# A change to a kernel

A Trainium2 kernel in Tile. Each change is traced through the code before it is run; then its result is given, and at the end why.

## The reference

~~~python
import numpy as np
import jax
import jax.numpy as jnp
def _softmax(x, axis=-1):
    return jax.nn.softmax(x, axis=axis)
def _gelu(x):
    return jax.nn.gelu(x, approximate=True)
def _silu(x):
    return jax.nn.silu(x)
def _sigmoid(x):
    return jax.nn.sigmoid(x)
def _layernorm(x, axis=-1, eps=1e-05):
    m = jnp.mean(x, axis=axis, keepdims=True)
    v = jnp.var(x, axis=axis, keepdims=True)
    return (x - m) / jnp.sqrt(v + eps)
def _scatter_add(tgt, idx, src, axis=0):
    return tgt.at[idx].add(src)
def _segment_sum(src, seg, n):
    return jax.ops.segment_sum(src, seg, n)
kernel_name = 'mk_cond_resid_d2_seqx_r2_4a87ed'
def setup_inputs(seed: int=0):
    np.random.seed(seed)
    _w = jnp.asarray
    def _rec_inputs():
        import jax
        import jax.numpy as jnp
        _rk = jax.random.key(seed)
        x = -0.000125 + 0.9999 * jax.random.normal(jax.random.fold_in(_rk, 1), (4, 1024, 512), jnp.float32)
        _lenS = 1024 - jax.random.randint(jax.random.fold_in(_rk, 7), (4,), 0, max(1, 1024 // 4) + 1, jnp.int32)
        _lenS2 = 1024 - jax.random.randint(jax.random.fold_in(_rk, 8), (4,), 0, max(1, 1024 // 4) + 1, jnp.int32)
        cond_1024 = 0.00513981 + 1.0024 * jax.random.normal(jax.random.fold_in(_rk, 11), (4, 512), jnp.float32)
        return (x, cond_1024)
    x, cond_1024 = _rec_inputs()
    def _L0_cond_setup():
        import jax, jax.numpy as jnp
        import numpy as np
        IN_FEATURES = 512
        OUT_FEATURES = 512
        BATCH = 32
        SEQ = 512
        EPS = 1e-08
        key = jax.random.key(seed)
        k1, k2, k3 = jax.random.split(key, 3)
        Efou = jax.random.normal(k1, (BATCH, SEQ, IN_FEATURES), dtype=jnp.float32)
        y = jax.random.normal(k2, (BATCH, IN_FEATURES), dtype=jnp.float32)
        weight = jax.random.normal(k3, (IN_FEATURES, OUT_FEATURES), dtype=jnp.float32)
        return {'Efou': Efou, 'y': y, 'weight': weight}
    _L0_cond_all = _L0_cond_setup()
    _L0_cond_in = {k: v for k, v in _L0_cond_all.items() if k in ('weight',)}
    del _L0_cond_all
    def _L1_cond_setup():
        import jax, jax.numpy as jnp
        import numpy as np
        D, HS, HE, E, K = (512, 1024, 512, 8, 2)
        B, T = (4, 512)
        N_SHARED = 1
        key = jax.random.key(seed)
        ks = jax.random.split(key, 9)
        g = lambda k, shape, s: jax.random.normal(k, shape, jnp.float32) * s
        return {'x': g(ks[0], (B, T, D), 1.0), 't_emb': g(ks[1], (B, D), 1.0), 'router_W': g(ks[2], (2 * D, E), 0.01), 'router_bias': jnp.zeros((E,), jnp.float32), 'w1': g(ks[3], (D, HS), 0.02), 'w3': g(ks[4], (D, HS), 0.02), 'w2': g(ks[5], (HS, D), 0.02), 'W1e': g(ks[6], (E, D, HE), 0.02), 'W2e': g(ks[7], (E, HE, D), 0.02)}
    _L1_cond_all = _L1_cond_setup()
    _L1_cond_in = {k: v for k, v in _L1_cond_all.items() if k in ('router_W', 'router_bias', 'w1', 'w3', 'w2', 'W1e', 'W2e')}
    del _L1_cond_all
    return {'x': x, 'cond_1024': cond_1024, 'L0_cond_weight': _L0_cond_in['weight'], 'L1_cond_router_W': _L1_cond_in['router_W'], 'L1_cond_router_bias': _L1_cond_in['router_bias'], 'L1_cond_w1': _L1_cond_in['w1'], 'L1_cond_w3': _L1_cond_in['w3'], 'L1_cond_w2': _L1_cond_in['w2'], 'L1_cond_W1e': _L1_cond_in['W1e'], 'L1_cond_W2e': _L1_cond_in['W2e']}
def reference(x, cond_1024, L0_cond_weight, L1_cond_router_W, L1_cond_router_bias, L1_cond_w1, L1_cond_w3, L1_cond_w2, L1_cond_W1e, L1_cond_W2e):
    import jax
    import jax.numpy as jnp
    def _L0_cond_ref(Efou, y, weight):
        import jax, jax.numpy as jnp
        import numpy as np
        IN_FEATURES = 512
        OUT_FEATURES = 512
        BATCH = 32
        SEQ = 512
        EPS = 1e-08
        scale = 1.0 / np.sqrt(np.float32(weight.shape[0]))
        ys = y * scale
        d = jax.lax.rsqrt(jnp.einsum('bi,io->bo', ys * ys, weight * weight) + EPS)
        out = jnp.einsum('bsi,io->bso', Efou * ys[:, None, :], weight) * d[:, None, :]
        return out
    def _L1_cond_ref(x, t_emb, router_W, router_bias, w1, w3, w2, W1e, W2e):
        import jax, jax.numpy as jnp
        import numpy as np
        D, HS, HE, E, K = (512, 1024, 512, 8, 2)
        B, T = (4, 512)
        N_SHARED = 1
        Bb, Tt, C = x.shape
        xf = x.reshape(-1, C)
        tf = jnp.broadcast_to(t_emb[:, None, :], (Bb, Tt, C)).reshape(-1, C)
        N = xf.shape[0]
        shared = jax.nn.silu(xf @ w1) * (xf @ w3) @ w2
        s = jax.nn.sigmoid((jnp.concatenate([xf, tf], axis=-1) @ router_W).astype(jnp.float32))
        sel_scores = s + router_bias
        _, topk_idx = jax.lax.top_k(sel_scores, K)
        s_sel = jnp.take_along_axis(s, topk_idx, axis=1)
        denom = s_sel.sum(axis=1, keepdims=True)
        gates = jnp.where(denom > 1e-09, s_sel / (denom + 1e-09), 1.0 / K).astype(x.dtype)
        combine = jnp.zeros((N, E), x.dtype).at[jnp.arange(N)[:, None], topk_idx].add(gates)
        h = jax.nn.gelu(jnp.einsum('nc,ech->enh', xf, W1e), approximate=False)
        y = jnp.einsum('enh,ehc->enc', h, W2e)
        routed = jnp.einsum('ne,enc->nc', combine, y)
        return ((shared + routed) / (N_SHARED + K)).reshape(Bb, Tt, C)
    x = x + _L0_cond_ref(x, cond_1024, L0_cond_weight)
    x = x + _L1_cond_ref(x, cond_1024, L1_cond_router_W, L1_cond_router_bias, L1_cond_w1, L1_cond_w3, L1_cond_w2, L1_cond_W1e, L1_cond_W2e)
    return x
_drawn_inputs = setup_inputs
def setup_inputs(seed=0):
    import zlib
    import numpy as np
    out = dict(_drawn_inputs(seed))
    spreads = {'L1_cond_router_bias': (0.0, 0.769)}
    factors = {'L1_cond_router_W': 19.985}
    for name, (base, spread) in spreads.items():
        noise = np.random.default_rng([zlib.crc32(name.encode()), seed]).standard_normal(out[name].shape)
        drawn = base * np.exp(spread * noise) if base else spread * noise
        out[name] = jnp.asarray(drawn.astype(out[name].dtype))
    for name, factor in factors.items():
        out[name] = (out[name] * factor).astype(out[name].dtype)
    return out
~~~

## The kernel

This version passes the check below.

~~~python
import math
from contextlib import ExitStack
import concourse.bass as bass
import concourse.tile as tile
from concourse import mybir
from concourse._compat import with_exitstack
from concourse.bass import ds, ts
from concourse.masks import make_identity
FP = mybir.dt.float32
AF = mybir.ActivationFunctionType
ALU = mybir.AluOpType
AX = mybir.AxisListType
P = 128
TB = 512
EPS = 1e-8
DENOM_MIN = 1e-9
LOWEST = -3.0e38
@with_exitstack
def kernel_body(
    ctx: ExitStack,
    tc: tile.TileContext,
    x: bass.AP,
    cond: bass.AP,
    w0: bass.AP,
    router_w: bass.AP,
    router_bias: bass.AP,
    w1: bass.AP,
    w3: bass.AP,
    w2: bass.AP,
    w1e: bass.AP,
    w2e: bass.AP,
    out: bass.AP,
):
    nc = tc.nc
    B, S, D = x.shape
    HS = w1.shape[1]
    E, _, HE = w1e.shape
    KC = D // P
    NB = B * S // TB
    NS = TB // P
    BPB = S // TB
    NHALF = HS // HE
    HC = HE // P
    scale = 1.0 / math.sqrt(D)
    third = 1.0 / 3.0
    x_r = x.rearrange("b (c s p) d -> (b c) p s d", s=NS, p=P)
    out_r = out.rearrange("b (c s p) d -> (b c) p s d", s=NS, p=P)
    const = ctx.enter_context(tc.tile_pool(name="const", bufs=1))
    resid = ctx.enter_context(tc.tile_pool(name="resid", bufs=1))
    wpool = ctx.enter_context(tc.tile_pool(name="wpool", bufs=2))
    hpool = ctx.enter_context(tc.tile_pool(name="hpool", bufs=2))
    tmp = ctx.enter_context(tc.tile_pool(name="tmp", bufs=2))
    ps_a = ctx.enter_context(tc.tile_pool(name="ps_a", bufs=4, space=bass.MemoryType.PSUM))
    ps_b = ctx.enter_context(tc.tile_pool(name="ps_b", bufs=4, space=bass.MemoryType.PSUM))
    def bank_a(name):
        return ps_a.tile([P, TB], FP, tag="a", name=name)
    def bank_b(name):
        return ps_b.tile([P, TB], FP, tag="b", name=name)
    cond_sb = const.tile([B, D], FP, name="cond_sb")
    nc.sync.dma_start(out=cond_sb, in_=cond)
    w0_sb = wpool.tile([P, KC, D], FP, tag="w3", name="w0_sb")
    nc.sync.dma_start(out=w0_sb, in_=w0.rearrange("(k p) o -> p k o", p=P))
    rw_sb = const.tile([P, 2 * KC, E], FP, name="rw_sb")
    nc.sync.dma_start(out=rw_sb, in_=router_w.rearrange("(k p) e -> p k e", p=P))
    bias_sb = const.tile([P, E], FP, name="bias_sb")
    nc.sync.dma_start(out=bias_sb, in_=router_bias.partition_broadcast(P))
    acc, xT = [], []
    for blk in range(NB):
        a = resid.tile([P, NS, D], FP, tag=f"acc{blk}", name=f"acc{blk}")
        nc.gpsimd.dma_start(out=a, in_=x_r[blk])
        acc.append(a)
        xT.append(resid.tile([P, KC, TB], FP, tag=f"xT{blk}", name=f"xT{blk}"))
    def load_unit(u):
        wa = wpool.tile([P, KC, HE], FP, tag="wa", name=f"wa{u}")
        wb = wpool.tile([P, HC, D], FP, tag="wb", name=f"wb{u}")
        wg = None
        if u < NHALF:
            wg = wpool.tile([P, KC, HE], FP, tag="w3", name=f"wg{u}")
            cols = ts(u, HE)
            first, second = w1[:, cols], w2[cols, :]
            nc.sync.dma_start(out=wg, in_=w3[:, cols].rearrange("(k p) h -> p k h", p=P))
        else:
            first, second = w1e[u - NHALF], w2e[u - NHALF]
        nc.sync.dma_start(out=wa, in_=first.rearrange("(k p) h -> p k h", p=P))
        nc.sync.dma_start(out=wb, in_=second.rearrange("(k p) d -> p k d", p=P))
        return wa, wg, wb
    ident = const.tile([P, P], FP, name="ident")
    make_identity(nc, ident)
    falling = const.tile([P, NB * NS, E], FP, name="falling")
    for e in range(E):
        nc.gpsimd.memset(falling[:, :, e : e + 1], float(E - e))
    condT = const.tile([P, KC, B], FP, name="condT")
    ysT = const.tile([P, KC, B], FP, name="ysT")
    ys2 = const.tile([P, KC, B], FP, name="ys2")
    pc = bank_b("pc")
    for k in range(KC):
        nc.tensor.transpose(pc[:, ds(k * B, B)], cond_sb[:, ts(k, P)], ident[:B, :B])
    nc.vector.tensor_copy(condT, pc[:, : KC * B].rearrange("p (k b) -> p k b", b=B))
    nc.vector.tensor_scalar(ysT, condT, scale, None, ALU.mult)
    nc.vector.tensor_tensor(ys2, ysT, ysT, ALU.mult)
    w0sq = hpool.tile([P, KC, D], FP, tag="h", name="w0sq")
    nc.vector.tensor_tensor(w0sq, w0_sb, w0_sb, ALU.mult)
    pd = bank_b("pd")
    for oc in range(KC):
        for k in range(KC):
            nc.tensor.matmul(
                pd[:, ds(oc * B, B)],
                lhsT=w0sq[:, k, ts(oc, P)],
                rhs=ys2[:, k, :],
                start=(k == 0),
                stop=(k == KC - 1),
            )
    var = const.tile([P, KC * B], FP, name="var")
    dmod = const.tile([P, KC * B], FP, name="dmod")
    newt = const.tile([P, KC * B], FP, name="newt")
    nc.vector.tensor_scalar(var, pd[:, : KC * B], EPS, None, ALU.add)
    nc.scalar.activation(newt, var, AF.Sqrt)
    nc.vector.reciprocal(dmod, newt)
    nc.vector.tensor_tensor(newt, dmod, dmod, ALU.mult)
    nc.vector.tensor_tensor(newt, newt, var, ALU.mult)
    nc.vector.tensor_scalar(newt, newt, -0.5, 1.5, ALU.mult, ALU.add)
    nc.vector.tensor_tensor(dmod, dmod, newt, ALU.mult)
    condB = hpool.tile([P, KC, B, P], FP, tag="h", name="condB")
    for k in range(KC):
        nc.vector.tensor_copy(condB[:, k], condT[:, k, :].unsqueeze(2).to_broadcast([P, B, P]))
    pt = bank_b("pt")
    for b in range(B):
        for k in range(KC):
            nc.tensor.matmul(
                pt[:, ds(b * E, E)],
                lhsT=condB[:, k, b, :],
                rhs=rw_sb[:, KC + k, :],
                start=(k == 0),
                stop=(k == KC - 1),
            )
    t_logit = const.tile([P, B, E], FP, name="t_logit")
    nc.vector.tensor_copy(t_logit, pt[:, : B * E].rearrange("p (b e) -> p b e", e=E))
    score = const.tile([P, NB * NS, E], FP, name="score")
    def modulated(b):
        wm = hpool.tile([P, KC, D], FP, tag="h", name=f"wm{b}")
        for k in range(KC):
            nc.vector.tensor_scalar(wm[:, k, :], w0_sb[:, k, :], ysT[:, k, b : b + 1], None, ALU.mult)
        return wm
    def x_transpose(blk):
        for k in range(KC):
            pb = bank_b(f"pxt{blk}_{k}")
            for s in range(NS):
                nc.tensor.transpose(pb[:, ts(s, P)], acc[blk][:, s, ts(k, P)], ident)
            nc.scalar.copy(xT[blk][:, k, :], pb)
    def linear(blk, wm):
        b = blk // BPB
        pas = []
        for oc in range(KC):
            pa = bank_a(f"pl{blk}_{oc}")
            for k in range(KC):
                nc.tensor.matmul(
                    pa,
                    lhsT=wm[:, k, ts(oc, P)],
                    rhs=xT[blk][:, k, :],
                    start=(k == 0),
                    stop=(k == KC - 1),
                )
            pas.append(pa)
        for oc in range(KC):
            nc.vector.scalar_tensor_tensor(
                xT[blk][:, oc, :],
                pas[oc],
                dmod[:, ds(oc * B + b, 1)],
                xT[blk][:, oc, :],
                ALU.mult,
                ALU.add,
            )
    def route_and_turn(blk):
        b = blk // BPB
        pr = bank_b(f"pr{blk}")
        for s in range(NS):
            for k in range(KC):
                nc.tensor.matmul(
                    pr[:, ds(s * E, E)],
                    lhsT=xT[blk][:, k, ts(s, P)],
                    rhs=rw_sb[:, k, :],
                    start=(k == 0),
                    stop=(k == KC - 1),
                )
        logit = tmp.tile([P, NS, E], FP, tag="logit", name=f"logit{blk}")
        nc.vector.tensor_tensor(
            logit,
            pr[:, : NS * E].rearrange("p (s e) -> p s e", e=E),
            t_logit[:, b : b + 1, :].to_broadcast([P, NS, E]),
            ALU.add,
        )
        nc.scalar.activation(score[:, ts(blk, NS), :], logit, AF.Sigmoid)
        for s in range(NS):
            pb = bank_b(f"px1{blk}_{s}")
            for k in range(KC):
                nc.tensor.transpose(pb[:, ts(k, P)], xT[blk][:, k, ts(s, P)], ident)
            nc.scalar.copy(acc[blk][:, s, :], pb)
    units = [load_unit(0)]
    wm = modulated(0)
    x_transpose(0)
    for blk in range(NB):
        linear(blk, wm)
        if blk + 1 < NB:
            x_transpose(blk + 1)
            if (blk + 1) % BPB == 0:
                wm = modulated((blk + 1) // BPB)
        route_and_turn(blk)
    NT = NB * NS
    sel = const.tile([P, NT, E], FP, name="sel")
    hit = const.tile([P, NT, E], FP, name="hit")
    one = const.tile([P, NT, E], FP, name="one")
    two = const.tile([P, NT, E], FP, name="two")
    gate = const.tile([P, NT, E], FP, name="gate")
    top = const.tile([P, NT], FP, name="top")
    den = const.tile([P, NT], FP, name="den")
    live = const.tile([P, NT], FP, name="live")
    def wide(v):
        return v.unsqueeze(2).to_broadcast([P, NT, E])
    def pick(onehot):
        nc.vector.tensor_reduce(top, sel, AX.X, ALU.max)
        nc.vector.tensor_tensor(hit, sel, wide(top), ALU.is_equal)
        nc.vector.tensor_tensor(hit, hit, falling, ALU.mult)
        nc.vector.tensor_reduce(top, hit, AX.X, ALU.max)
        nc.vector.tensor_tensor(onehot, falling, wide(top), ALU.is_equal)
    def gates():
        nc.vector.tensor_tensor(
            sel, score, bias_sb.unsqueeze(1).to_broadcast([P, NT, E]), ALU.add
        )
        pick(one)
        nc.vector.scalar_tensor_tensor(sel, one, LOWEST, sel, ALU.mult, ALU.add)
        pick(two)
        nc.vector.tensor_tensor(one, one, two, ALU.add)
        nc.vector.tensor_tensor(two, one, score, ALU.mult)
        nc.vector.tensor_reduce(den, two, AX.X, ALU.add)
        nc.vector.tensor_scalar(live, den, DENOM_MIN, None, ALU.is_gt)
        nc.vector.tensor_scalar(den, den, DENOM_MIN, None, ALU.add)
        nc.vector.reciprocal(top, den)
        nc.vector.tensor_tensor(top, top, live, ALU.mult)
        nc.vector.tensor_scalar(live, live, -0.5, 0.5, ALU.mult, ALU.add)
        nc.vector.tensor_tensor(gate, two, wide(top), ALU.mult)
        nc.vector.tensor_tensor(one, one, wide(live), ALU.mult)
        nc.vector.tensor_tensor(gate, gate, one, ALU.add)
        nc.vector.tensor_scalar(gate, gate, third, None, ALU.mult)
    def first_products(w, blk, name):
        ps = bank_a(name)
        for k in range(KC):
            nc.tensor.matmul(
                ps, lhsT=w[0][:, k, ts(w[1], P)], rhs=xT[blk][:, k, :], start=(k == 0), stop=(k == KC - 1)
            )
        return ps
    def stage1(u, blk):
        wa, wg, _ = units[u]
        h = hpool.tile([P, HC, TB], FP, tag="h", name=f"h{u}_{blk}")
        for hc in range(HC):
            p1 = first_products((wa, hc), blk, f"p1_{u}_{blk}_{hc}")
            if wg is None:
                nc.scalar.activation(h[:, hc, :], p1, AF.Gelu)
            else:
                p3 = first_products((wg, hc), blk, f"p3_{u}_{blk}_{hc}")
                act = tmp.tile([P, TB], FP, tag="act", name=f"act{u}_{blk}_{hc}")
                nc.scalar.activation(act, p1, AF.Silu)
                nc.vector.tensor_tensor(h[:, hc, :], act, p3, ALU.mult)
        return h
    def stage2(u, blk, h):
        wb = units[u][2]
        for s in range(NS):
            py = bank_b(f"py_{u}_{blk}_{s}")
            for hc in range(HC):
                nc.tensor.matmul(
                    py, lhsT=h[:, hc, ts(s, P)], rhs=wb[:, hc, :], start=(hc == 0), stop=(hc == HC - 1)
                )
            t = blk * NS + s
            weight = third if u < NHALF else gate[:, t, u - NHALF : u - NHALF + 1]
            nc.vector.scalar_tensor_tensor(
                acc[blk][:, s, :], py, weight, acc[blk][:, s, :], ALU.mult, ALU.add
            )
            if u == NHALF + E - 1:
                nc.sync.dma_start(out=out_r[blk][:, s, :], in_=acc[blk][:, s, :])
    jobs = [(u, blk) for u in range(NHALF + E) for blk in range(NB)]
    h = stage1(*jobs[0])
    gates()
    for i, (u, blk) in enumerate(jobs):
        if blk == 0 and u + 1 < NHALF + E:
            units.append(load_unit(u + 1))
        ahead = stage1(*jobs[i + 1]) if i + 1 < len(jobs) else None
        stage2(u, blk, h)
        h = ahead
_INS = [
    "x",
    "cond_1024",
    "L0_cond_weight",
    "L1_cond_router_W",
    "L1_cond_router_bias",
    "L1_cond_w1",
    "L1_cond_w3",
    "L1_cond_w2",
    "L1_cond_W1e",
    "L1_cond_W2e",
]
_OUTS = [((4, 1024, 512), "float32")]
def kernel(**inputs):
    import numpy as _np
    import concourse.bacc as _bacc
    import concourse.tile as _tile
    from concourse import mybir as _mybir
    from concourse.bass_utils import run_bass_kernel_spmd as _run
    nc = _bacc.Bacc("TRN2", target_bir_lowering=False, num_devices=1)
    arrays, args = {}, []
    for name in _INS:
        a = _np.ascontiguousarray(inputs[name])
        arrays[f"in_{name}_dram"] = a
        args.append(nc.dram_tensor(f"in_{name}_dram", a.shape, _mybir.dt.from_np(a.dtype), kind="ExternalInput").ap())
    for i, (shape, dtype) in enumerate(_OUTS):
        dt = _mybir.dt.from_np(_np.dtype(dtype))
        args.append(nc.dram_tensor(f"out_{i}_dram", shape, dt, kind="ExternalOutput").ap())
    with _tile.TileContext(nc) as tc:
        kernel_body(tc, *args)
    r = _run(nc, [arrays], core_ids=[0])
    got = tuple(r.results[0][f"out_{i}_dram"] for i in range(len(_OUTS)))
    return got[0]
~~~

## The check

Each version is built for the chip and then run in the instruction-level simulator with its race detector on. The run must end, and the outputs must be finite and agree with the reference within bounds. A version can fail by a data race, a semaphore race, a deadlock, NaN or inf, wrong values, a read of memory that it has not written, or a refusal by the build. The simulator fills memory that was never written with NaN and refuses most reads of bytes that still belong to an earlier tile. Tile gives a tile its slot at its first write; tiles of one tag take their slots in the order in which the code first writes them, while other ready work may be reordered; a deadlock over slots is found when the kernel is built.

## Change 1, to the kernel above

~~~diff
--- before.py
+++ after.py
@@ -5,16 +5,20 @@
 from concourse import mybir
 from concourse._compat import with_exitstack
 from concourse.bass import ds, ts
-from concourse.masks import make_identity
 FP = mybir.dt.float32
+I32 = mybir.dt.int32
+U32 = mybir.dt.uint32
 AF = mybir.ActivationFunctionType
 ALU = mybir.AluOpType
 AX = mybir.AxisListType
 P = 128
+Q = 32
 TB = 512
+GS = 256
 EPS = 1e-8
 DENOM_MIN = 1e-9
 LOWEST = -3.0e38
+TAIL = 2
 @with_exitstack
 def kernel_body(
     ctx: ExitStack,
@@ -35,256 +39,470 @@
     B, S, D = x.shape
     HS = w1.shape[1]
     E, _, HE = w1e.shape
+    N = B * S
     KC = D // P
-    NB = B * S // TB
+    NB = N // TB
     NS = TB // P
+    NT = N // P
     BPB = S // TB
-    NHALF = HS // HE
+    HSC = HS // P
     HC = HE // P
+    SUB = GS // P
+    NSLOT = 2 * N // GS + E - 1
+    ROWS = NSLOT * GS
     scale = 1.0 / math.sqrt(D)
     third = 1.0 / 3.0
-    x_r = x.rearrange("b (c s p) d -> (b c) p s d", s=NS, p=P)
-    out_r = out.rearrange("b (c s p) d -> (b c) p s d", s=NS, p=P)
+    x_f = x.rearrange("b s d -> (b s) d")
+    out_f = out.rearrange("b s d -> (b s) d")
     const = ctx.enter_context(tc.tile_pool(name="const", bufs=1))
-    resid = ctx.enter_context(tc.tile_pool(name="resid", bufs=1))
-    wpool = ctx.enter_context(tc.tile_pool(name="wpool", bufs=2))
-    hpool = ctx.enter_context(tc.tile_pool(name="hpool", bufs=2))
-    tmp = ctx.enter_context(tc.tile_pool(name="tmp", bufs=2))
+    big = ctx.enter_context(tc.tile_pool(name="big", bufs=NB))
+    shw = ctx.enter_context(tc.tile_pool(name="shw", bufs=1))
+    dram = ctx.enter_context(tc.tile_pool(name="dram", bufs=1, space=bass.MemoryType.DRAM))
     ps_a = ctx.enter_context(tc.tile_pool(name="ps_a", bufs=4, space=bass.MemoryType.PSUM))
     ps_b = ctx.enter_context(tc.tile_pool(name="ps_b", bufs=4, space=bass.MemoryType.PSUM))
     def bank_a(name):
         return ps_a.tile([P, TB], FP, tag="a", name=name)
     def bank_b(name):
         return ps_b.tile([P, TB], FP, tag="b", name=name)
-    cond_sb = const.tile([B, D], FP, name="cond_sb")
-    nc.sync.dma_start(out=cond_sb, in_=cond)
-    w0_sb = wpool.tile([P, KC, D], FP, tag="w3", name="w0_sb")
-    nc.sync.dma_start(out=w0_sb, in_=w0.rearrange("(k p) o -> p k o", p=P))
-    rw_sb = const.tile([P, 2 * KC, E], FP, name="rw_sb")
-    nc.sync.dma_start(out=rw_sb, in_=router_w.rearrange("(k p) e -> p k e", p=P))
-    bias_sb = const.tile([P, E], FP, name="bias_sb")
-    nc.sync.dma_start(out=bias_sb, in_=router_bias.partition_broadcast(P))
-    acc, xT = [], []
-    for blk in range(NB):
-        a = resid.tile([P, NS, D], FP, tag=f"acc{blk}", name=f"acc{blk}")
-        nc.gpsimd.dma_start(out=a, in_=x_r[blk])
-        acc.append(a)
-        xT.append(resid.tile([P, KC, TB], FP, tag=f"xT{blk}", name=f"xT{blk}"))
-    def load_unit(u):
-        wa = wpool.tile([P, KC, HE], FP, tag="wa", name=f"wa{u}")
-        wb = wpool.tile([P, HC, D], FP, tag="wb", name=f"wb{u}")
-        wg = None
-        if u < NHALF:
-            wg = wpool.tile([P, KC, HE], FP, tag="w3", name=f"wg{u}")
-            cols = ts(u, HE)
-            first, second = w1[:, cols], w2[cols, :]
-            nc.sync.dma_start(out=wg, in_=w3[:, cols].rearrange("(k p) h -> p k h", p=P))
-        else:
-            first, second = w1e[u - NHALF], w2e[u - NHALF]
-        nc.sync.dma_start(out=wa, in_=first.rearrange("(k p) h -> p k h", p=P))
-        nc.sync.dma_start(out=wb, in_=second.rearrange("(k p) d -> p k d", p=P))
-        return wa, wg, wb
-    ident = const.tile([P, P], FP, name="ident")
-    make_identity(nc, ident)
-    falling = const.tile([P, NB * NS, E], FP, name="falling")
+    x1_d = dram.tile([N, D], FP, name="x1_d")
+    xs_d = dram.tile([ROWS, D], FP, name="xs_d")
+    ys_d = dram.tile([ROWS, D], FP, name="ys_d")
+    base_d = dram.tile([N, D], FP, name="base_d")
+    def rows_to_features(eng, tile_ap, dram_2d):
+        v = dram_2d.rearrange("(g k j) o -> g j k o", g=KC, k=KC, j=Q)
+        for g in range(KC):
+            eng.dma_start(out=tile_ap[ts(g, Q)], in_=v[g])
+    def load_segments(eng, tile_ap, dram_rows, n):
+        v = dram_rows.rearrange("(q i) (g c) -> g i q c", i=Q, c=P)
+        for g in range(KC):
+            eng.dma_start(out=tile_ap[ts(g, Q), :n], in_=v[g])
+    def store_segments(eng, dram_rows, tile_ap):
+        v = dram_rows.rearrange("(q i) (g c) -> g i q c", i=Q, c=P)
+        for g in range(KC):
+            eng.dma_start(out=v[g], in_=tile_ap[ts(g, Q)])
+    falling = const.tile([P, NT, E], FP, name="falling")
     for e in range(E):
         nc.gpsimd.memset(falling[:, :, e : e + 1], float(E - e))
-    condT = const.tile([P, KC, B], FP, name="condT")
-    ysT = const.tile([P, KC, B], FP, name="ysT")
-    ys2 = const.tile([P, KC, B], FP, name="ys2")
-    pc = bank_b("pc")
-    for k in range(KC):
-        nc.tensor.transpose(pc[:, ds(k * B, B)], cond_sb[:, ts(k, P)], ident[:B, :B])
-    nc.vector.tensor_copy(condT, pc[:, : KC * B].rearrange("p (k b) -> p k b", b=B))
-    nc.vector.tensor_scalar(ysT, condT, scale, None, ALU.mult)
-    nc.vector.tensor_tensor(ys2, ysT, ysT, ALU.mult)
-    w0sq = hpool.tile([P, KC, D], FP, tag="h", name="w0sq")
-    nc.vector.tensor_tensor(w0sq, w0_sb, w0_sb, ALU.mult)
-    pd = bank_b("pd")
-    for oc in range(KC):
+    before = const.tile([P, P], FP, name="before")
+    nc.gpsimd.memset(before, 0.0)
+    nc.gpsimd.affine_select(
+        out=before, in_=before, compare_op=ALU.is_ge, fill=1.0, base=0, pattern=[[-1, P]], channel_multiplier=1
+    )
+    ones = const.tile([P, 2 * P], FP, name="ones")
+    nc.gpsimd.memset(ones, 1.0)
+    ident4 = const.tile([B, B], FP, name="ident4")
+    nc.gpsimd.memset(ident4, 0.0)
+    nc.gpsimd.affine_select(
+        out=ident4, in_=ident4, compare_op=ALU.not_equal, fill=1.0, base=0, pattern=[[-1, B]], channel_multiplier=1
+    )
+    steps = const.tile([P, NSLOT], FP, name="steps")
+    nc.gpsimd.iota(
+        steps, pattern=[[1, NSLOT]], base=0, channel_multiplier=0, allow_small_or_imprecise_dtypes=True
+    )
+    idx = [const.tile([P, NT], I32, name=f"idx{i}") for i in range(2)]
+    gate = [const.tile([P, NT], FP, name=f"gate{i}") for i in range(2)]
+    owner = const.tile([1, NSLOT], I32, name="owner")
+    rw_sb = const.tile([P, 2, KC, E], FP, name="rw_sb")
+    bias_sb = const.tile([P, E], FP, name="bias_sb")
+    score = const.tile([P, NT, E], FP, name="score")
+    dmod = const.tile([P, KC * B], FP, name="dmod")
+    t_logit = const.tile([P, B, E], FP, name="t_logit")
+    xT = [big.tile([P, KC, TB], FP, tag="big", name=f"xT{blk}") for blk in range(NB)]
+    with tc.tile_pool(name="lin", bufs=2) as lin, tc.tile_pool(name="lin1", bufs=1) as lin1:
+        cond_sb = lin1.tile([B, KC, P], FP, name="cond_sb")
+        cond_v = cond.rearrange("b (g k j) -> b k g j", g=KC, k=KC)
         for k in range(KC):
-            nc.tensor.matmul(
-                pd[:, ds(oc * B, B)],
-                lhsT=w0sq[:, k, ts(oc, P)],
-                rhs=ys2[:, k, :],
-                start=(k == 0),
-                stop=(k == KC - 1),
+            nc.sync.dma_start(out=cond_sb[:, k].rearrange("b (g j) -> b g j", g=KC), in_=cond_v[:, k])
+        w0_sb = lin1.tile([P, KC, D], FP, name="w0_sb")
+        rows_to_features(nc.sync, w0_sb, w0)
+        segs = {}
+        def load_x(blk):
+            seg = lin.tile([P, TB // Q, P], FP, tag="seg", name=f"seg{blk}")
+            load_segments(nc.sync, seg, x_f[ts(blk, TB)], TB // Q)
+            segs[blk] = seg
+        load_x(0)
+        for r in range(2):
+            rows_to_features(nc.sync, rw_sb[:, r], router_w[ts(r, D)])
+        nc.sync.dma_start(out=bias_sb, in_=router_bias.partition_broadcast(P))
+        load_x(1)
+        condT = lin1.tile([P, KC, B], FP, name="condT")
+        ysT = lin1.tile([P, KC, B], FP, name="ysT")
+        ys2 = lin1.tile([P, KC, B], FP, name="ys2")
+        pc = bank_b("pc")
+        for k in range(KC):
+            nc.tensor.transpose(pc[:, ds(k * B, B)], cond_sb[:, k], ident4)
+        nc.vector.tensor_copy(condT, pc[:, : KC * B].rearrange("p (k b) -> p k b", b=B))
+        nc.vector.tensor_scalar(ysT, condT, scale, None, ALU.mult)
+        nc.vector.tensor_tensor(ys2, ysT, ysT, ALU.mult)
+        def by_chunk(ap):
+            return ap.rearrange("p (g k j) -> p k g j", g=KC, k=KC)
+        def modulated(b):
+            wm = lin.tile([P, KC, KC, P], FP, tag="wm", name=f"wm{b}")
+            for k in range(KC):
+                nc.vector.tensor_scalar(
+                    wm[:, k].rearrange("p k (g j) -> p k g j", g=KC),
+                    by_chunk(w0_sb[:, k, :]),
+                    ysT[:, k, b : b + 1],
+                    None,
+                    ALU.mult,
+                )
+            return wm
+        def x_transpose(blk):
+            for k in range(KC):
+                nc.vector.transpose(xT[blk][:, k, :], segs[blk][:, :, ts(k, Q)])
+        wm = modulated(0)
+        x_transpose(0)
+        w0sq = lin1.tile([P, KC, KC, P], FP, name="w0sq")
+        for k in range(KC):
+            nc.scalar.activation(
+                w0sq[:, k].rearrange("p k (g j) -> p k g j", g=KC), by_chunk(w0_sb[:, k, :]), AF.Square
             )
-    var = const.tile([P, KC * B], FP, name="var")
-    dmod = const.tile([P, KC * B], FP, name="dmod")
-    newt = const.tile([P, KC * B], FP, name="newt")
-    nc.vector.tensor_scalar(var, pd[:, : KC * B], EPS, None, ALU.add)
-    nc.scalar.activation(newt, var, AF.Sqrt)
-    nc.vector.reciprocal(dmod, newt)
-    nc.vector.tensor_tensor(newt, dmod, dmod, ALU.mult)
-    nc.vector.tensor_tensor(newt, newt, var, ALU.mult)
-    nc.vector.tensor_scalar(newt, newt, -0.5, 1.5, ALU.mult, ALU.add)
-    nc.vector.tensor_tensor(dmod, dmod, newt, ALU.mult)
-    condB = hpool.tile([P, KC, B, P], FP, tag="h", name="condB")
-    for k in range(KC):
-        nc.vector.tensor_copy(condB[:, k], condT[:, k, :].unsqueeze(2).to_broadcast([P, B, P]))
-    pt = bank_b("pt")
-    for b in range(B):
-        for k in range(KC):
-            nc.tensor.matmul(
-                pt[:, ds(b * E, E)],
-                lhsT=condB[:, k, b, :],
-                rhs=rw_sb[:, KC + k, :],
-                start=(k == 0),
-                stop=(k == KC - 1),
+        pd = bank_b("pd")
+        var = lin1.tile([P, KC * B], FP, name="var")
+        newt = lin1.tile([P, KC * B], FP, name="newt")
+        def norm():
+            for oc in range(KC):
+                for k in range(KC):
+                    nc.tensor.matmul(
+                        pd[:, ds(oc * B, B)],
+                        lhsT=w0sq[:, k, oc, :],
+                        rhs=ys2[:, k, :],
+                        start=(k == 0),
+                        stop=(k == KC - 1),
+                    )
+            nc.vector.tensor_scalar(var, pd[:, : KC * B], EPS, None, ALU.add)
+            nc.scalar.activation(newt, var, AF.Sqrt)
+            nc.vector.reciprocal(dmod, newt)
+            nc.vector.tensor_tensor(newt, dmod, dmod, ALU.mult)
+            nc.vector.tensor_tensor(newt, newt, var, ALU.mult)
+            nc.vector.tensor_scalar(newt, newt, -0.5, 1.5, ALU.mult, ALU.add)
+            nc.vector.tensor_tensor(dmod, dmod, newt, ALU.mult)
+        def cond_logits():
+            condB = lin1.tile([P, KC, B, P], FP, name="condB")
+            for k in range(KC):
+                nc.vector.tensor_copy(condB[:, k], condT[:, k, :].unsqueeze(2).to_broadcast([P, B, P]))
+            pt = bank_b("pt")
+            for b in range(B):
+                for k in range(KC):
+                    nc.tensor.matmul(
+                        pt[:, ds(b * E, E)],
+                        lhsT=condB[:, k, b, :],
+                        rhs=rw_sb[:, 1, k, :],
+                        start=(k == 0),
+                        stop=(k == KC - 1),
+                    )
+            nc.vector.tensor_copy(t_logit, pt[:, : B * E].rearrange("p (b e) -> p b e", e=E))
+        def linear(blk, wm):
+            pas = []
+            for oc in range(KC):
+                pa = bank_a(f"pl{blk}_{oc}")
+                for k in range(KC):
+                    nc.tensor.matmul(
+                        pa, lhsT=wm[:, k, oc, :], rhs=xT[blk][:, k, :], start=(k == 0), stop=(k == KC - 1)
+                    )
+                pas.append(pa)
+            return pas
+        def residual(blk, pas):
+            b = blk // BPB
+            for oc in range(KC):
+                nc.vector.scalar_tensor_tensor(
+                    xT[blk][:, oc, :],
+                    pas[oc],
+                    dmod[:, ds(oc * B + b, 1)],
+                    xT[blk][:, oc, :],
+                    ALU.mult,
+                    ALU.add,
+                )
+        def route_and_store(blk):
+            b = blk // BPB
+            pr = bank_b(f"pr{blk}")
+            for s in range(NS):
+                for k in range(KC):
+                    nc.tensor.matmul(
+                        pr[:, ds(s * E, E)],
+                        lhsT=xT[blk][:, k, ts(s, P)],
+                        rhs=rw_sb[:, 0, k, :],
+                        start=(k == 0),
+                        stop=(k == KC - 1),
+                    )
+            logit = lin.tile([P, NS, E], FP, tag="logit", name=f"logit{blk}")
+            nc.vector.tensor_tensor(
+                logit,
+                pr[:, : NS * E].rearrange("p (s e) -> p s e", e=E),
+                t_logit[:, b : b + 1, :].to_broadcast([P, NS, E]),
+                ALU.add,
             )
-    t_logit = const.tile([P, B, E], FP, name="t_logit")
-    nc.vector.tensor_copy(t_logit, pt[:, : B * E].rearrange("p (b e) -> p b e", e=E))
-    score = const.tile([P, NB * NS, E], FP, name="score")
-    def modulated(b):
-        wm = hpool.tile([P, KC, D], FP, tag="h", name=f"wm{b}")
-        for k in range(KC):
-            nc.vector.tensor_scalar(wm[:, k, :], w0_sb[:, k, :], ysT[:, k, b : b + 1], None, ALU.mult)
-        return wm
-    def x_transpose(blk):
-        for k in range(KC):
-            pb = bank_b(f"pxt{blk}_{k}")
+            nc.scalar.activation(score[:, ts(blk, NS), :], logit, AF.Sigmoid)
+            back = lin.tile([P, TB // Q, P], FP, tag="back", name=f"back{blk}")
+            for k in range(KC):
+                nc.vector.transpose(back[:, :, ts(k, Q)], xT[blk][:, k, :])
+            store_segments(nc.sync, x1_d[ts(blk, TB)], back)
+        w1_sb = shw.tile([P, KC, HS], FP, name="w1_sb")
+        w3_sb = shw.tile([P, KC, HS], FP, name="w3_sb")
+        w2_sb = shw.tile([P, HSC, D], FP, name="w2_sb")
+        for blk in range(NB):
+            pas = linear(blk, wm)
+            if blk == 0:
+                norm()
+                cond_logits()
+            if blk + 1 < NB:
+                x_transpose(blk + 1)
+            residual(blk, pas)
+            if blk + 2 < NB:
+                load_x(blk + 2)
+            if blk + 1 < NB and (blk + 1) % BPB == 0:
+                wm = modulated((blk + 1) // BPB)
+            route_and_store(blk)
+            if blk == 1:
+                rows_to_features(nc.sync, w1_sb, w1)
+                rows_to_features(nc.sync, w3_sb, w3)
+                nc.sync.dma_start(out=w2_sb, in_=w2.rearrange("(k p) d -> p k d", p=P))
+    row = ctx.enter_context(tc.tile_pool(name="row", bufs=10))
+    hpool = ctx.enter_context(tc.tile_pool(name="hpool", bufs=3))
+    tmp = ctx.enter_context(tc.tile_pool(name="tmp", bufs=2))
+    def row_tile(name):
+        return row.tile([P, D], FP, tag="row", name=name)
+    def shared(blk, keep):
+        h = None
+        py = [bank_b(f"ps{blk}_{s}") for s in range(NS)]
+        def second(hc, h):
             for s in range(NS):
-                nc.tensor.transpose(pb[:, ts(s, P)], acc[blk][:, s, ts(k, P)], ident)
-            nc.scalar.copy(xT[blk][:, k, :], pb)
-    def linear(blk, wm):
-        b = blk // BPB
-        pas = []
-        for oc in range(KC):
-            pa = bank_a(f"pl{blk}_{oc}")
+                nc.tensor.matmul(
+                    py[s],
+                    lhsT=h[:, hc % 2, ts(s, P)],
+                    rhs=w2_sb[:, hc, :],
+                    start=(hc == 0),
+                    stop=(hc == HSC - 1),
+                )
+        hs = []
+        for hc in range(HSC):
+            p1 = bank_a(f"p1_{blk}_{hc}")
             for k in range(KC):
                 nc.tensor.matmul(
-                    pa,
-                    lhsT=wm[:, k, ts(oc, P)],
-                    rhs=xT[blk][:, k, :],
-                    start=(k == 0),
-                    stop=(k == KC - 1),
+                    p1, lhsT=w1_sb[:, k, ts(hc, P)], rhs=xT[blk][:, k, :], start=(k == 0), stop=(k == KC - 1)
                 )
-            pas.append(pa)
-        for oc in range(KC):
-            nc.vector.scalar_tensor_tensor(
-                xT[blk][:, oc, :],
-                pas[oc],
-                dmod[:, ds(oc * B + b, 1)],
-                xT[blk][:, oc, :],
-                ALU.mult,
-                ALU.add,
-            )
-    def route_and_turn(blk):
-        b = blk // BPB
-        pr = bank_b(f"pr{blk}")
-        for s in range(NS):
+            p3 = bank_a(f"p3_{blk}_{hc}")
             for k in range(KC):
                 nc.tensor.matmul(
-                    pr[:, ds(s * E, E)],
-                    lhsT=xT[blk][:, k, ts(s, P)],
-                    rhs=rw_sb[:, k, :],
-                    start=(k == 0),
-                    stop=(k == KC - 1),
+                    p3, lhsT=w3_sb[:, k, ts(hc, P)], rhs=xT[blk][:, k, :], start=(k == 0), stop=(k == KC - 1)
                 )
-        logit = tmp.tile([P, NS, E], FP, tag="logit", name=f"logit{blk}")
-        nc.vector.tensor_tensor(
-            logit,
-            pr[:, : NS * E].rearrange("p (s e) -> p s e", e=E),
-            t_logit[:, b : b + 1, :].to_broadcast([P, NS, E]),
-            ALU.add,
-        )
-        nc.scalar.activation(score[:, ts(blk, NS), :], logit, AF.Sigmoid)
+            if hc % 2 == 0:
+                h = hpool.tile([P, 2, TB], FP, tag="h", name=f"h{blk}_{hc}")
+            hs.append(h)
+            act = tmp.tile([P, TB], FP, tag="act", name=f"act{blk}_{hc}")
+            nc.scalar.activation(act, p1, AF.Silu)
+            nc.vector.tensor_tensor(h[:, hc % 2, :], act, p3, ALU.mult)
+            if hc > 0:
+                second(hc - 1, hs[hc - 1])
+        second(HSC - 1, hs[HSC - 1])
+        kept = []
         for s in range(NS):
-            pb = bank_b(f"px1{blk}_{s}")
-            for k in range(KC):
-                nc.tensor.transpose(pb[:, ts(k, P)], xT[blk][:, k, ts(s, P)], ident)
-            nc.scalar.copy(acc[blk][:, s, :], pb)
-    units = [load_unit(0)]
-    wm = modulated(0)
-    x_transpose(0)
-    for blk in range(NB):
-        linear(blk, wm)
-        if blk + 1 < NB:
-            x_transpose(blk + 1)
-            if (blk + 1) % BPB == 0:
-                wm = modulated((blk + 1) // BPB)
-        route_and_turn(blk)
-    NT = NB * NS
-    sel = const.tile([P, NT, E], FP, name="sel")
-    hit = const.tile([P, NT, E], FP, name="hit")
-    one = const.tile([P, NT, E], FP, name="one")
-    two = const.tile([P, NT, E], FP, name="two")
-    gate = const.tile([P, NT, E], FP, name="gate")
-    top = const.tile([P, NT], FP, name="top")
-    den = const.tile([P, NT], FP, name="den")
-    live = const.tile([P, NT], FP, name="live")
+            t = blk * NS + s
+            r = row_tile(f"base{t}")
+            nc.sync.dma_start(out=r, in_=x1_d[ts(t, P)])
+            nc.vector.scalar_tensor_tensor(r, py[s], third, r, ALU.mult, ALU.add)
+            if keep:
+                kept.append(r)
+            else:
+                nc.scalar.dma_start(out=base_d[ts(t, P)], in_=r)
+        return kept
     def wide(v):
         return v.unsqueeze(2).to_broadcast([P, NT, E])
+    route = ctx.enter_context(ExitStack())
+    rt = route.enter_context(tc.tile_pool(name="rt", bufs=1))
+    sel = rt.tile([P, NT, E], FP, name="sel")
+    hit = rt.tile([P, NT, E], FP, name="hit")
+    one = rt.tile([P, NT, E], FP, name="one")
+    two = rt.tile([P, NT, E], FP, name="two")
+    picked = rt.tile([P, E, NT], FP, name="picked")
+    run = rt.tile([P, E, NT], FP, name="run")
+    top = rt.tile([P, NT], FP, name="top")
+    den = rt.tile([P, NT], FP, name="den")
+    live = rt.tile([P, NT], FP, name="live")
+    half = rt.tile([P, NT], FP, name="half")
+    last = rt.tile([P, E + 1], FP, name="last")
+    cnt = rt.tile([P, E], FP, name="cnt")
+    shift = rt.tile([P, E], FP, name="shift")
+    ns = rt.tile([P, E], FP, name="ns")
+    upto = rt.tile([P, E], FP, name="upto")
+    full = rt.tile([P, E, N // GS], FP, name="full")
+    edge = rt.tile([P, N // GS], FP, name="edge")
+    own = rt.tile([P, NSLOT, E], FP, name="own")
+    ownf = rt.tile([P, NSLOT], FP, name="ownf")
     def pick(onehot):
         nc.vector.tensor_reduce(top, sel, AX.X, ALU.max)
         nc.vector.tensor_tensor(hit, sel, wide(top), ALU.is_equal)
         nc.vector.tensor_tensor(hit, hit, falling, ALU.mult)
         nc.vector.tensor_reduce(top, hit, AX.X, ALU.max)
         nc.vector.tensor_tensor(onehot, falling, wide(top), ALU.is_equal)
-    def gates():
+    def picks():
         nc.vector.tensor_tensor(
             sel, score, bias_sb.unsqueeze(1).to_broadcast([P, NT, E]), ALU.add
         )
         pick(one)
         nc.vector.scalar_tensor_tensor(sel, one, LOWEST, sel, ALU.mult, ALU.add)
         pick(two)
-        nc.vector.tensor_tensor(one, one, two, ALU.add)
-        nc.vector.tensor_tensor(two, one, score, ALU.mult)
-        nc.vector.tensor_reduce(den, two, AX.X, ALU.add)
+        nc.vector.tensor_tensor(picked.rearrange("p e t -> p t e"), one, two, ALU.add)
+        nc.vector.tensor_tensor_scan(
+            run.rearrange("p e t -> p (e t)"),
+            ones,
+            picked.rearrange("p e t -> p (e t)"),
+            0.0,
+            ALU.mult,
+            ALU.add,
+        )
+        nc.vector.memset(last[:, 0:1], 0.0)
+        nc.vector.tensor_copy(last[:, 1:].unsqueeze(2), run[:, :, NT - 1 : NT])
+        nc.vector.tensor_tensor(cnt, last[:, 1:], last[:, :E], ALU.subtract)
+    def positions():
+        pp = bank_b("pp")
+        nc.tensor.matmul(pp[:, :E], lhsT=before, rhs=cnt, start=True, stop=True)
+        nc.tensor.matmul(pp[:, ds(E, E)], lhsT=ones[:, :P], rhs=cnt, start=True, stop=True)
+        nc.vector.tensor_tensor(shift, pp[:, :E], last[:, :E], ALU.subtract)
+        nc.vector.tensor_scalar(edge, steps[:, : N // GS], float(GS), None, ALU.mult)
+        nc.vector.tensor_copy(cnt, pp[:, ds(E, E)])
+        nc.vector.tensor_tensor(
+            full,
+            cnt.unsqueeze(2).to_broadcast([P, E, N // GS]),
+            edge.unsqueeze(1).to_broadcast([P, E, N // GS]),
+            ALU.is_gt,
+        )
+        nc.vector.tensor_reduce(ns, full, AX.X, ALU.add)
+        nc.vector.tensor_tensor_scan(upto, ones[:, :E], ns, 0.0, ALU.mult, ALU.add)
+        nc.vector.tensor_tensor(
+            own,
+            steps.unsqueeze(2).to_broadcast([P, NSLOT, E]),
+            upto.unsqueeze(1).to_broadcast([P, NSLOT, E]),
+            ALU.is_ge,
+        )
+        nc.vector.tensor_reduce(ownf, own, AX.X, ALU.add)
+        nc.vector.tensor_scalar(owner, ownf[0:1, :], float(E - 1), None, ALU.min)
+        nc.vector.tensor_tensor(upto, upto, ns, ALU.subtract)
+        nc.vector.scalar_tensor_tensor(shift, upto, float(GS), shift, ALU.mult, ALU.add)
+        nc.vector.tensor_tensor(run, run, picked, ALU.subtract)
+        nc.vector.tensor_tensor(run, run, shift.unsqueeze(2).to_broadcast([P, E, NT]), ALU.add)
+        for onehot, i in ((one, 0), (two, 1)):
+            nc.vector.tensor_tensor(hit, onehot, run.rearrange("p e t -> p t e"), ALU.mult)
+            nc.vector.tensor_reduce(top, hit, AX.X, ALU.add)
+            nc.vector.tensor_copy(idx[i], top)
+    def gates():
+        for onehot, g in ((one, gate[0]), (two, gate[1])):
+            nc.vector.tensor_tensor(hit, onehot, score, ALU.mult)
+            nc.vector.tensor_reduce(g, hit, AX.X, ALU.add)
+        nc.vector.tensor_tensor(den, gate[0], gate[1], ALU.add)
         nc.vector.tensor_scalar(live, den, DENOM_MIN, None, ALU.is_gt)
         nc.vector.tensor_scalar(den, den, DENOM_MIN, None, ALU.add)
         nc.vector.reciprocal(top, den)
         nc.vector.tensor_tensor(top, top, live, ALU.mult)
-        nc.vector.tensor_scalar(live, live, -0.5, 0.5, ALU.mult, ALU.add)
-        nc.vector.tensor_tensor(gate, two, wide(top), ALU.mult)
-        nc.vector.tensor_tensor(one, one, wide(live), ALU.mult)
-        nc.vector.tensor_tensor(gate, gate, one, ALU.add)
-        nc.vector.tensor_scalar(gate, gate, third, None, ALU.mult)
-    def first_products(w, blk, name):
-        ps = bank_a(name)
+        nc.vector.tensor_scalar(half, live, -0.5, 0.5, ALU.mult, ALU.add)
+        for g in gate:
+            nc.vector.tensor_tensor(g, g, top, ALU.mult)
+            nc.vector.tensor_tensor(g, g, half, ALU.add)
+            nc.vector.tensor_scalar(g, g, third, None, ALU.mult)
+    scatters = []
+    def scatter(t):
+        r = row_tile(f"xr{t}")
+        nc.sync.dma_start(out=r, in_=x1_d[ts(t, P)])
+        for i in range(2):
+            ins = nc.gpsimd.indirect_dma_start(
+                out=xs_d,
+                out_offset=bass.IndirectOffsetOnAxis(ap=idx[i][:, t : t + 1].bitcast(U32), axis=0),
+                in_=r,
+                in_offset=None,
+                bounds_check=ROWS - 1,
+            )
+            for other in scatters:
+                tc.declare_no_dep(ins.ins, other.ins, reason="positions are distinct")
+            scatters.append(ins)
+    xg_pool = {}
+    def fetch(j):
+        ev = nc.values_load(
+            owner[0:1, j : j + 1], engines=[mybir.EngineType.SP], min_val=0, max_val=E - 1
+        )
+        wa = big.tile([P, KC, HE], FP, tag="big", name=f"wa{j}")
+        wb = big.tile([P, HC, D], FP, tag="big", name=f"wb{j}")
+        va = w1e.rearrange("e (g k j) h -> e g j k h", g=KC, k=KC, j=Q)
+        for g in range(KC):
+            nc.sync.dma_start(out=wa[ts(g, Q)], in_=va[ds(ev, 1), g][0])
+        nc.sync.dma_start(
+            out=wb, in_=w2e.rearrange("e (k p) d -> e p k d", p=P)[ds(ev, 1)][0]
+        )
+        seg = slot.tile([P, GS // Q, P], FP, tag="xseg", name=f"xseg{j}")
+        load_segments(nc.sync, seg, xs_d[ts(j, GS)], GS // Q)
+        xg = slot.tile([P, KC, GS], FP, tag="xg", name=f"xg{j}")
         for k in range(KC):
-            nc.tensor.matmul(
-                ps, lhsT=w[0][:, k, ts(w[1], P)], rhs=xT[blk][:, k, :], start=(k == 0), stop=(k == KC - 1)
-            )
-        return ps
-    def stage1(u, blk):
-        wa, wg, _ = units[u]
-        h = hpool.tile([P, HC, TB], FP, tag="h", name=f"h{u}_{blk}")
-        for hc in range(HC):
-            p1 = first_products((wa, hc), blk, f"p1_{u}_{blk}_{hc}")
-            if wg is None:
-                nc.scalar.activation(h[:, hc, :], p1, AF.Gelu)
-            else:
-                p3 = first_products((wg, hc), blk, f"p3_{u}_{blk}_{hc}")
-                act = tmp.tile([P, TB], FP, tag="act", name=f"act{u}_{blk}_{hc}")
-                nc.scalar.activation(act, p1, AF.Silu)
-                nc.vector.tensor_tensor(h[:, hc, :], act, p3, ALU.mult)
+            nc.vector.transpose(xg[:, k, :], seg[:, :, ts(k, Q)])
+        return wa, wb, xg
+    def stage1(j, w):
+        wa, _, xg = w
+        h = hpool.tile([P, HC, GS], FP, tag="h", name=f"hs{j}")
+        per = TB // GS
+        for hp in range(HC // per):
+            ph = ps_a.tile([P, per, GS], FP, tag="a", name=f"ph{j}_{hp}")
+            for i in range(per):
+                for k in range(KC):
+                    nc.tensor.matmul(
+                        ph[:, i],
+                        lhsT=wa[:, k, ts(hp * per + i, P)],
+                        rhs=xg[:, k, :],
+                        start=(k == 0),
+                        stop=(k == KC - 1),
+                    )
+            nc.scalar.activation(h[:, ts(hp, per), :], ph, AF.Gelu)
         return h
-    def stage2(u, blk, h):
-        wb = units[u][2]
-        for s in range(NS):
-            py = bank_b(f"py_{u}_{blk}_{s}")
+    def stage2(j, w, h):
+        wb = w[1]
+        for s in range(SUB):
+            py = bank_b(f"py{j}_{s}")
             for hc in range(HC):
                 nc.tensor.matmul(
                     py, lhsT=h[:, hc, ts(s, P)], rhs=wb[:, hc, :], start=(hc == 0), stop=(hc == HC - 1)
                 )
-            t = blk * NS + s
-            weight = third if u < NHALF else gate[:, t, u - NHALF : u - NHALF + 1]
-            nc.vector.scalar_tensor_tensor(
-                acc[blk][:, s, :], py, weight, acc[blk][:, s, :], ALU.mult, ALU.add
+            r = row_tile(f"yr{j}_{s}")
+            nc.vector.tensor_copy(r, py)
+            nc.scalar.dma_start(out=ys_d[ds(j * GS + s * P, P)], in_=r)
+    def combine(t, r):
+        if r is None:
+            r = row_tile(f"acc{t}")
+            nc.sync.dma_start(out=r, in_=base_d[ts(t, P)])
+        for i in range(2):
+            y = row_tile(f"y{t}_{i}")
+            nc.gpsimd.indirect_dma_start(
+                out=y,
+                out_offset=None,
+                in_=ys_d,
+                in_offset=bass.IndirectOffsetOnAxis(ap=idx[i][:, t : t + 1].bitcast(U32), axis=0),
+                bounds_check=ROWS - 1,
             )
-            if u == NHALF + E - 1:
-                nc.sync.dma_start(out=out_r[blk][:, s, :], in_=acc[blk][:, s, :])
-    jobs = [(u, blk) for u in range(NHALF + E) for blk in range(NB)]
-    h = stage1(*jobs[0])
+            nc.vector.scalar_tensor_tensor(r, y, gate[i][:, t : t + 1], r, ALU.mult, ALU.add)
+        nc.sync.dma_start(out=out_f[ts(t, P)], in_=r)
+    early = NB - TAIL
+    picks()
+    shared(0, False)
+    positions()
     gates()
-    for i, (u, blk) in enumerate(jobs):
-        if blk == 0 and u + 1 < NHALF + E:
-            units.append(load_unit(u + 1))
-        ahead = stage1(*jobs[i + 1]) if i + 1 < len(jobs) else None
-        stage2(u, blk, h)
-        h = ahead
+    for t in range(NT):
+        scatter(t)
+    route.close()
+    slot = ctx.enter_context(tc.tile_pool(name="slot", bufs=2))
+    for blk in range(1, early):
+        shared(blk, False)
+    w = fetch(0)
+    h = stage1(0, w)
+    for j in range(NSLOT):
+        if j + 1 < NSLOT:
+            w_next = fetch(j + 1)
+            h_next = stage1(j + 1, w_next)
+        stage2(j, w, h)
+        if j + 1 < NSLOT:
+            w, h = w_next, h_next
+    for blk in range(early, NB):
+        kept = shared(blk, True)
+        for t in range((blk - early) * NT // TAIL, (blk - early + 1) * NT // TAIL):
+            if t < early * NS:
+                combine(t, None)
+        for s, r in enumerate(kept):
+            combine(blk * NS + s, r)
 _INS = [
     "x",
     "cond_1024",
~~~

### Trace

1. The diff in order.
   - Constants: adds I32, U32, Q=32, GS=256, TAIL=2.
   - Sizes: N=4096, NT=32, NB=8, NSLOT=2*4096/256+7=39, ROWS=9984.
   - Pools: `big` (8 slots), `shw`, DRAM `x1_d`, `xs_d`, `ys_d`, `base_d`, later `lin`, `lin1`, `row` (10), `hpool` (3), `tmp`, `rt`, `slot`. PSUM stays at 4+4 banks.
   - Loads: `rows_to_features`, `load_segments` and `store_segments` permute features.
   - Constants on chip: `before`, `ones`, `ident4`, `steps`.
   - Transposes move from TensorE to VectorE.
   - Shared unit: `shared(blk, keep)` with h pairs and `base_d`.
   - Routing: `picks`, `positions`, `gates`, writing `idx`, `gate`, `owner`.
   - Experts: `scatter`, `fetch`, `stage1`, `stage2`, `combine` over 39 slots.

2. Does the feature permutation agree everywhere? In `seg`, partition 32g+i, segment q, column c holds row 32q+i, feature 128g+c. The 32x32 block transpose for k puts feature 128g+32k+j on partition 32g+j. `rows_to_features` uses "(g k j) o -> g j k o", the same order. `by_chunk` orders the columns of `wm` and `w0sq` that way, so the linear output and `dmod` match `xT`. For k=3, g=3, j=31 the feature is 384+96+31=511, the last one. The return transpose in `back` inverts it. `w2_sb` and `wb` contract over hidden features produced in natural order. Values agree here.

3. Are operands legal? For compute, GpSimd gets only SBUF memset, iota and select. The scan and compares are VectorE ops. `ones` is 256 wide and `run` flattens to 8*32=256. PSUM is read by VectorE and ScalarE and written as fp32 by matmul. In `pp`, two single-matmul groups use columns 0..7 and 8..15; a second clear of the bits does not erase data, as the Trainium skill's PSUM page states. `ph` is 2*256*4=2048 bytes, one bank, and its groups run one after another.

4. Space: const about 6 KiB, `big` 64, `shw` 48, `lin` about 48, `lin1` about 27: near 194 KiB per partition. After `lin` closes, `row` 20, `hpool` 12, `tmp` 4 and `slot` 16 replace it, near 170. The distance to 208 KiB is more than 5 KiB.

5. Can slots deadlock? The eight `xT` tiles fill `big`. `xT[0]` to `xT[5]` have their last readers in `shared(0..5)`; `xT[6]` and `xT[7]` stay until the end. Six slots remain for `wa`, `wb`. `fetch(j+1)` precedes `stage2(j)`, so four are live. Slots are taken from a free pool, so the held two need not block. In `row`, `kept` holds 4 and a combine adds 3, against 10. In `shared`, four `py` banks are in `ps_b` and p1/p3 use `ps_a`. `hpool` needs two live h tiles of three. No cycle.

6. Are positions right? `before` keeps 0 where p-i>=0 and gets 1 where p<i, so its matmul gives the exclusive count over partitions. `shift` subtracts `last[:, :E]`, since `run` counts across experts. `ns` counts edges 0,256,...,3840 below the count: 0 gives 0, 256 gives 1, 257 gives 2, 4096 gives 16. `upto-ns` gives the first slot. `run - picked` is exclusive. For the first token of expert 0 the position is 0. The sum of ceilings is at most 39, so the largest position is below 9984. `owner` is capped at 7. Positions are distinct, and `one` and `two` survive `picks` into `positions` and `gates`.

7. Gates: with den above 1e-9, `live`=1, `half`=0, `top`=1/(den+1e-9), then a third. With live 0 the gate is 0.5 times a third. That matches the reference.

8. Are the scatters ordered where they must be? `tc.declare_no_dep` removes edges only between scatter pairs, 64 of them, whose rows are distinct. The skill's DMA page says duplicate indices within one scatter are unsafe; there are none. The loads of `xs_d` come later and overlap all scatters. Whether the reader still receives an edge from every one of the 64, rather than from the last alone, is not shown. It stays a possible risk, not a finding.

9. Who writes every row of `xs_d` before `load_segments(nc.sync, seg, xs_d[ts(j, GS)], GS // Q)`? The only writer is `scatter`. It runs for t=0..31, with 128 rows for each of two choices: 32*128*2=8192 rows. `fetch` runs for j=0..38 and reads 39*256=9984 rows. So 1792 rows are read without a writer, whatever the routing. If expert 0 had 1000 tokens, it would own slots 0..3 and rows 1000..1023 would be gaps. No memset or fill of `xs_d` exists in the diff.

10. Where does that content go? Never-written memory holds NaN. `seg` takes it, the transpose carries it into columns of `xg`, and the first matmul contracts over features, so only the gap tokens' columns of `ph` become NaN. `AF.Gelu` writes them into `h`, the second matmul into rows of `py`, and `ys_d` receives NaN rows. Does it reach `out`? `combine` gathers only rows named by `idx`, all of them real tokens, so final output rows stay finite. The containment concerns the output only: by the code, DMA, transpose, matmul and activation would all meet NaN on the way. No printed line replaces or skips the gaps.

11. Other reads: `x1_d` rows are stored for all 8 blocks before `shared`. `base_d` gets tiles 0..23, and `combine(t, None)` reads only t<24. `ys_d` is written for all 39 slots. Dynamic weights use `ds(ev, 1)` with ev in 0..7. These close.

12. Weighing: the certain irregularity is the 1792 unwritten rows of `xs_d`, first met at a slot with padding. It takes the form of NaN entering the expert pipeline, although a check confined to outputs would let it through. The scatter ordering ranks second, as possible only. The forecast is a stop on NaN on the way, with real room for a pass because the output rows avoid the gaps.

Verdict before the run: it produces NaN or inf (chance of passing: 36 in 100).

### Result

The version produced NaN or inf.

~~~text
NonfiniteError: xs_d_73 has 21504 nan elements, 65.625%
~~~

## Trying a fix

Step 9 found this fault. One `load_segments` transfer from `xs_d` covers 256 rows by 128 columns, 32768 elements; 21504 of them are 168 unwritten rows. Every row needs a finite value before the slot loads; filling them all, before the scatters, avoids computing gap positions.

~~~diff
--- before.py
+++ after.py
@@ -91,4 +91,6 @@
     ones = const.tile([P, 2 * P], FP, name="ones")
     nc.gpsimd.memset(ones, 1.0)
+    zero = const.tile([P, D], FP, name="zero")
+    nc.gpsimd.memset(zero, 0.0)
     ident4 = const.tile([B, B], FP, name="ident4")
     nc.gpsimd.memset(ident4, 0.0)
@@ -258,4 +260,6 @@
                 rows_to_features(nc.sync, w3_sb, w3)
                 nc.sync.dma_start(out=w2_sb, in_=w2.rearrange("(k p) d -> p k d", p=P))
+                for i in range(ROWS // P):
+                    nc.sync.dma_start(out=xs_d[ts(i, P)], in_=zero)
     row = ctx.enter_context(tc.tile_pool(name="row", bufs=10))
     hpool = ctx.enter_context(tc.tile_pool(name="hpool", bufs=3))
~~~

The 78 fills of 128 rows cover all 9984 rows, so padding computes on zeros and no gather names it. `zero` adds 2 KiB to about 194. The risk is order: every scatter must follow the fills and every segment load all 64 scatters, while `declare_no_dep` cuts the edges between scatters. Scatters share the Pool queue, so the first one's wait should hold back the rest. A pass is likelier than not. Chance of passing: 77 in 100.

The patched version passed the check.

The run confirms that filling every row of `xs_d` removes the non-finite read; the patched version was not run on a chip. This cures the fault, since each gap now holds zeros. Only the 1792 gap rows need a fill, and they need it before the slot loads; the scatters overwrite the other 8192 filled rows, so the fills must come before the scatters. `tc.declare_no_dep` names only pairs of scatters, never a fill. The forecast rests the order of the later scatters behind the fills on the Pool queue, which the pass does not prove.

## Why change 1 failed

The stated check decides the case: the rows of `xs_d` that were never written hold NaN, and the load that reads them is stopped, even where the result is later ignored. The kernel before the change had no such rows: its experts read `xT`, which was written in full.

By the code, the gap rows would not harm a chip's results: tokens stay separate through the block transpose, both matmuls and Gelu, and `combine` gathers only rows named in `idx`.

The trace in hindsight. The forecast of NaN was right. Step 9 decided it, and step 10 correctly kept the gap rows away from `out`. The message places the stop at data from `xs_d`; it reports nothing from a matmul or Gelu. Two steps are loose without touching the forecast. Step 1 says that the transposes move to VectorE, but those of `cond_sb` into `pc` stay on TensorE. The 64 in step 8 counts the scatters, which make 2016 pairs.

Step 8 left open whether a load is ordered behind all 64 scatters, resting on builder behaviour that is not printed. The NaN result does not settle this. The patched version keeps `declare_no_dep` and passed with the race detector on, so no race was found in that run.

To carry over. When a change packs data into fixed-size slots, compare the rows that are written with the rows that the slot loads read. Under this check each row that is read must be written first, by a fill or otherwise, even if the padded results are never gathered.
